# A change to a kernel

A Trainium2 kernel in Tile for eight cores. Each change is traced through the code before it is run; then its result is given, and at the end why.

## The inputs

From the reference program:

~~~python
kernel_name = 'mk_xattn_seq_d1_seqx_r2_80a393'
~~~

The reference program's inputs, by name, type and shape, before any split over the cores:

~~~text
x: bfloat16 [16, 512, 512]
ctx_1024: bfloat16 [16, 512, 512]
L0_xattn_Wq: bfloat16 [512, 512]
L0_xattn_bq: bfloat16 [512]
L0_xattn_Wk: bfloat16 [512, 512]
L0_xattn_bk: bfloat16 [512]
L0_xattn_Wv: bfloat16 [512, 512]
L0_xattn_bv: bfloat16 [512]
L0_xattn_Wo: bfloat16 [512, 512]
L0_xattn_bo: bfloat16 [512]
L0_xattn_ln1_g: bfloat16 [512]
L0_xattn_ln1_b: bfloat16 [512]
L0_xattn_W1: bfloat16 [512, 2048]
L0_xattn_b1: bfloat16 [2048]
L0_xattn_W2: bfloat16 [2048, 512]
L0_xattn_b2: bfloat16 [512]
L0_xattn_ln2_g: bfloat16 [512]
L0_xattn_ln2_b: bfloat16 [512]
~~~

## The kernel

This version passes the check below.

~~~python
from contextlib import ExitStack
import concourse.bass as bass
import concourse.tile as tile
from concourse import mybir
from concourse.libnrt import PhysicalAddress, get_dma_mask_from_physical, logical_to_physical_core_id
from concourse.masks import make_identity
BF = mybir.dt.bfloat16
F32 = mybir.dt.float32
I32 = mybir.dt.int32
AF = mybir.ActivationFunctionType
OP = mybir.AluOpType
ENG = mybir.EngineType
CORES = ("core_a", "core_b", "hbm")
SHIFT = 28.0
SCALE = 1.0 / (32.0 ** 0.5)
RL_LO = 1.7e-38
RL_HI = 1.6e32
VAR_HI = 1e30
ET_BUFS = 7
def input_shard_spec():
    return {"x": (CORES, None, None), "ctx_1024": (CORES, None, None)}
def kernel(tc, ins, outs):
    nc = tc.nc
    out = outs[0][:, :, :].rearrange("(r b) (n p) d -> r b n p d", b=2, p=128)
    x, cx = ins["x"], ins["ctx_1024"]
    W = {k: ins["L0_xattn_" + k] for k in
         ("Wq", "bq", "Wk", "bk", "Wv", "bv", "Wo", "bo", "ln1_g", "ln1_b", "W1", "b1", "W2", "b2", "ln2_g", "ln2_b")}
    with ExitStack() as es:
        P1 = es.enter_context(tc.sbuf_pool(name="const", bufs=1))
        PW = es.enter_context(tc.sbuf_pool(name="work", bufs=3))
        PD = es.enter_context(tc.psum_pool(name="ps_d", bufs=4))
        PS = es.enter_context(tc.psum_pool(name="ps_s", bufs=1))
        early = ExitStack()
        PX = early.enter_context(tc.sbuf_pool(name="early", bufs=1))
        ident = P1.tile([128, 128], BF, name="ident")
        make_identity(nc, ident[:])
        ctile = PX.tile([128, 4, 512], BF, name="ctile")
        cT = [PX.tile([128, 4, 512], BF, name=f"cT{b}") for b in range(2)]
        xT = [PX.tile([128, 4, 512], BF, name=f"xT{b}") for b in range(2)]
        xtile = [P1.tile([128, 4, 512], BF, name=f"xtile{b}") for b in range(2)]
        w = {k: (P1 if k == "Wo" else PX).tile([128, 4, 512], BF, name="w" + k) for k in ("Wq", "Wk", "Wv", "Wo")}
        w1 = P1.tile([128, 4, 2048], BF, name="w1")
        w2 = P1.tile([128, 16, 512], BF, name="w2")
        brow = P1.tile([32, 128], BF, name="brow")
        bc = {}
        def ld(t, src):
            nc.sync.dma_start(out=t[:], in_=src.rearrange("(n p) d -> p n d", p=128))
        def ldbc(k, eng):
            bc[k] = P1.tile([128, 512], BF, name="bc_" + k)
            eng.dma_start(out=bc[k][:], in_=W[k].rearrange("(o d) -> o d", o=1).broadcast_to([128, 512]))
        def ldT(dst, src):
            nc.sync.dma_start_transpose(out=dst[:], in_=src)
        def ldhalves(t, src):
            for i in range(2):
                nc.sync.dma_start(out=t[:, 2 * i:2 * i + 2, :],
                                  in_=src[256 * i:256 * i + 256].rearrange("(n p) d -> p n d", p=128))
        ldhalves(ctile, cx[0])
        ld(w["Wk"], W["Wk"])
        for i, k in enumerate(("bk", "bq", "ln1_g", "ln1_b")):
            nc.scalar.dma_start(out=brow[4 * i:4 * i + 4, :], in_=W[k].rearrange("(t p) -> t p", p=128))
        nc.scalar.dma_start(out=brow[16:32, :], in_=W["b1"].rearrange("(t p) -> t p", p=128))
        ldhalves(xtile[0], x[0])
        ld(w["Wq"], W["Wq"])
        ldbc("bv", nc.sync)
        ld(w["Wv"], W["Wv"])
        ldT(cT[1], cx[1])
        ldT(xT[1], x[1])
        ldbc("bo", nc.sync)
        ld(w["Wo"], W["Wo"])
        ld(xtile[1], x[1])
        for k in ("ln1_g", "ln1_b", "b2"):
            ldbc(k, nc.sync)
        nc.sync.dma_start(out=w1[:], in_=W["W1"].rearrange("(n p) d -> p n d", p=128))
        zero = P1.tile([128, 512], BF, name="zero")
        nc.vector.memset(zero[:], 0.0)
        onec = P1.tile([128, 1], BF, name="onec")
        nc.vector.memset(onec[:], 1.0)
        nshift = P1.tile([128, 1], F32, name="nshift")
        nc.vector.memset(nshift[:], -SHIFT)
        nhalf = P1.tile([128, 1], F32, name="nhalf")
        nc.vector.memset(nhalf[:], -0.5)
        mask = P1.tile([128, 128], BF, name="mask")
        mask0 = P1.tile([128, 128], BF, name="mask0")
        nc.gpsimd.memset(mask[:], 1.0)
        nc.gpsimd.affine_select(out=mask[:], in_=mask[:], pattern=[[1, 128]], compare_op=OP.is_gt,
                                fill=0.0, base=0, channel_multiplier=-1)
        nc.gpsimd.tensor_copy(mask0[:], mask[:])
        nc.gpsimd.memset(mask0[0:1, 0:1], 1.0)
        bcol = P1.tile([128, 32], F32, name="bcol")
        BK, BQ, G1, B1L, BF1 = 0, 4, 8, 12, 16
        V, qT, kT, cN = [], [], [], []
        for b in range(2):
            V.append(PX.tile([128, 4, 16, 33], BF, name=f"V{b}"))
            nc.gpsimd.memset(V[b][:, :, :, 32:33], 1.0)
            qT.append(PX.tile([128, 4, 512], BF, name=f"qT{b}"))
            kT.append(PX.tile([128, 4, 512], BF, name=f"kT{b}"))
            cN.append(P1.tile([128, 4, 512], BF, name=f"cN{b}"))
        rls = P1.tile([128, 8, 16], F32, name="rls")
        mvs = P1.tile([128, 8, 2], F32, name="mvs")
        x1T = [P1.tile([128, 4, 512], BF, name=f"x1T{b}") for b in range(2)]
        x1 = [P1.tile([128, 4, 512], BF, name=f"x1_{b}") for b in range(2)]
        hT = P1.tile([128, 16, 512], BF, name="hT")
        bcb2 = P1.tile([128, 512], BF, name="bcb2")
        last = {}
        def acc(dt=F32):
            return PD.tile([128, 512], dt, name="d")
        def transpose_one(dst, src, n, on_act=False):
            p = acc(BF)
            for t in range(4):
                nc.tensor.transpose(p[:, 128 * t:128 * t + 128], src[:, n, 128 * t:128 * t + 128], ident[:])
            o, i = dst[:, :, 128 * n:128 * n + 128], p[:].rearrange("p (t q) -> p t q", t=4)
            if on_act:
                nc.scalar.copy(o, i)
            else:
                nc.vector.tensor_copy(o, i)
        def proj(dst, wt, src, m, bias, on_act=False, cols=slice(0, 512)):
            p = acc()
            for t in range(4):
                nc.tensor.matmul(p[:, cols], lhsT=wt[:, t, 128 * m:128 * m + 128], rhs=src[:, t, cols],
                                 start=(t == 0), stop=(t == 3))
            if on_act:
                nc.scalar.activation(dst[:, m, cols], p[:, cols], AF.Identity, bias=bcol[:, bias + m:bias + m + 1])
            else:
                nc.vector.tensor_scalar(out=dst[:, m, cols], in0=p[:, cols], scalar1=bcol[:, bias + m:bias + m + 1],
                                        scalar2=None, op0=OP.add)
        def vproj(b, cT, n):
            p = acc()
            for t in range(4):
                nc.tensor.matmul(p[:], lhsT=cT[:, t, 128 * n:128 * n + 128], rhs=w["Wv"][:, t, :],
                                 start=(t == 0), stop=(t == 3))
            nc.vector.tensor_tensor(out=V[b][:, n, :, 0:32], in0=p[:].rearrange("p (h d) -> p h d", d=32),
                                    in1=bc["bv"][:].rearrange("p (h d) -> p h d", d=32), op=OP.add)
        ets = {}
        def score_step(b, items):
            ps = PS.tile([128, 4, 512], F32, name="s")
            e = PX.tile([128, 4, 512], BF, name="et", bufs=ET_BUFS)
            N = 0
            diag = []
            for g, kb, k in items:
                q0 = max(128 * kb, 256 * k)
                w_ = 256 * k + 256 - q0
                for j in range(4):
                    r = 32 * j
                    nc.tensor.matmul(ps[:, j, N:N + w_], lhsT=kT[b][r:r + 32, g, 128 * kb:128 * kb + 128],
                                     rhs=qT[b][r:r + 32, g, q0:q0 + w_], start=True, stop=True)
                if kb >= 2 * k:
                    diag.append((kb, e[:, :, N:N + 128]))
                ets[b, g, kb, k] = (e, N - q0)
                N += w_
            nc.scalar.activation(e[:, :, 0:N], ps[:, :, 0:N], AF.Exp, bias=nshift[:], scale=SCALE)
            def masks():
                for i, (kb, d) in enumerate(diag):
                    mk = mask0 if kb == 0 else mask
                    eng = nc.gpsimd if i == len(diag) - 1 else nc.vector
                    eng.tensor_tensor(out=d, in0=d, in1=mk[:].unsqueeze(1).broadcast_to([128, 4, 128]), op=OP.mult)
            return masks
        def av_half(b, g, k):
            pc = PD.tile([128, 512], F32, name="d")
            for q in range(2):
                qb = 2 * k + q
                for h in range(4):
                    o = pc[:, 132 * q + 33 * h:132 * q + 33 * h + 33]
                    seq = [x for x in (2, 3, 1, 0) if x <= qb]
                    for i, kb in enumerate(seq):
                        e, off = ets[b, g, kb, k]
                        off += 128 * qb
                        nc.tensor.matmul(o, lhsT=e[:, h, off:off + 128], rhs=V[b][:, kb, 4 * g + h, :],
                                         start=(i == 0), stop=(i == len(seq) - 1))
            pv = pc[:, 0:264].rearrange("p (s e) -> p s e", e=33)
            rl = rls[:, 4 * b + g, 8 * k:8 * k + 8]
            nc.vector.reciprocal(rl, pv[:, :, 32])
            nc.vector.tensor_tensor(out=cN[b][:, 2 * k:2 * k + 2, 128 * g:128 * g + 128].rearrange("p q (h d) -> p q h d", d=32),
                                    in0=pv[:, :, 0:32].rearrange("p (q h) d -> p q h d", h=4),
                                    in1=rl.rearrange("p (q h) -> p q h", h=4).unsqueeze(3).broadcast_to([128, 2, 4, 32]),
                                    op=OP.mult)
            if g == 3 and k == 0:
                nc.vector.memset(cN[b][0:1, 0, :], 0.0)
        def safe_attention(b):
            for h in range(16):
                g, r = h // 4, 32 * (h % 4)
                for qb in range(4):
                    nk = 128 * qb + 128
                    ps = PD.tile([128, 512], F32, name="d")
                    nc.tensor.matmul(ps[:, 0:nk], lhsT=qT[b][r:r + 32, g, 128 * qb:128 * qb + 128],
                                     rhs=kT[b][r:r + 32, g, 0:nk], start=True, stop=True)
                    sc = PW.tile([128, 512], F32, name="s1", bufs=4)
                    nc.vector.tensor_copy(sc[:, 0:nk], ps[:, 0:nk])
                    diag = sc[:, 128 * qb:nk]
                    if qb == 0:
                        nc.gpsimd.affine_select(out=diag[:, 1:128], in_=diag[:, 1:128], pattern=[[-1, 127]], compare_op=OP.is_gt,
                                                fill=-1e30, base=-1, channel_multiplier=1)
                    else:
                        nc.gpsimd.affine_select(out=diag, in_=diag, pattern=[[-1, 128]], compare_op=OP.is_gt,
                                                fill=-1e30, base=0, channel_multiplier=1)
                    m = PW.tile([128, 1], F32, name="fm")
                    nc.vector.reduce_max(m[:], sc[:, 0:nk], axis=mybir.AxisListType.X)
                    nc.vector.tensor_scalar(out=m[:], in0=m[:], scalar1=-SCALE, scalar2=None, op0=OP.mult)
                    e = PW.tile([128, 512], BF, name="fe", bufs=2)
                    nc.scalar.activation(e[:, 0:nk], sc[:, 0:nk], AF.Exp, bias=m[:], scale=SCALE)
                    pt = PD.tile([128, 512], BF, name="d")
                    for k in range(qb + 1):
                        nc.tensor.transpose(pt[:, 128 * k:128 * k + 128], e[:, 128 * k:128 * k + 128], ident[:])
                    eT = PW.tile([128, 512], BF, name="y")
                    nc.vector.tensor_copy(eT[:, 0:nk], pt[:, 0:nk])
                    pc = PD.tile([128, 512], F32, name="d")
                    for k in range(qb + 1):
                        nc.tensor.matmul(pc[:, 0:33], lhsT=eT[:, 128 * k:128 * k + 128], rhs=V[b][:, k, h, :],
                                         start=(k == 0), stop=(k == qb))
                    fr = PW.tile([128, 1], F32, name="fr")
                    nc.vector.reciprocal(fr[:], pc[:, 32:33])
                    nc.vector.tensor_scalar(out=cN[b][:, qb, 32 * h:32 * h + 32], in0=pc[:, 0:32],
                                            scalar1=fr[:], scalar2=None, op0=OP.mult)
            nc.vector.memset(cN[b][0:1, 0, :], 0.0)
        def rstd(mv):
            rs = PW.tile([128, 1], F32, name="rs", bufs=5)
            nc.vector.tensor_scalar(out=rs[:], in0=mv[:, 1:2], scalar1=1e-5, scalar2=None, op0=OP.add)
            last[ENG.Pool] = nc.gpsimd.tensor_tensor(out=rs[:], in0=rs[:], in1=nhalf[:], op=OP.pow)
            return rs
        ctxT = [P1.tile([128, 4, 512], BF, name="ctxT")] * 2
        def o_proj(b, n):
            p = acc()
            for t in range(4):
                last[ENG.PE] = nc.tensor.matmul(p[:], lhsT=ctxT[b][:, t, 128 * n:128 * n + 128], rhs=w["Wo"][:, t, :],
                                 start=(t == 0), stop=(t == 3))
            s = PW.tile([128, 512], F32, name="s1", bufs=4)
            nc.vector.tensor_tensor(out=s[:], in0=p[:], in1=xtile[b][:, n, :], op=OP.add)
            st = PW.tile([128, 6], F32, name="st", bufs=4)
            nc.vector.bn_stats(st[:], s[:])
            mv = mvs[:, 4 * b + n, :]
            last[ENG.DVE] = nc.vector.bn_aggr(mv, st[:])
            rs = rstd(mv)
            def norm():
                nc.vector.tensor_scalar(out=cN[b][:, n, :], in0=s[:], scalar1=mv[:, 0:1], scalar2=rs[:],
                                        op0=OP.subtract, op1=OP.mult)
            return norm
        def x_norm(b, n):
            xn = cN[b][:, n, :]
            pt = acc(BF)
            for t in range(4):
                nc.tensor.transpose(pt[:, 128 * t:128 * t + 128], xn[:, 128 * t:128 * t + 128], ident[:])
            for t in range(4):
                o, i = x1T[b][:, t, 128 * n:128 * n + 128], pt[:, 128 * t:128 * t + 128]
                if t % 2 and b == 1:
                    nc.scalar.activation(o, i, AF.Identity, bias=bcol[:, B1L + t:B1L + t + 1], scale=bcol[:, G1 + t:G1 + t + 1])
                else:
                    nc.vector.tensor_scalar(out=o, in0=i, scalar1=bcol[:, G1 + t:G1 + t + 1],
                                            scalar2=bcol[:, B1L + t:B1L + t + 1], op0=OP.mult, op1=OP.add)
        def x1_op(b, n):
            xn = cN[b][:, n, :]
            nc.gpsimd.tensor_tensor(out=x1[b][:, n, :], in0=xn, in1=bc["ln1_g"][:], op=OP.mult)
            nc.gpsimd.tensor_tensor(out=x1[b][:, n, :], in0=x1[b][:, n, :], in1=bcb2[:], op=OP.add)
        def out_proj(b):
            for n in range(4):
                transpose_one(ctxT[b], cN[b], n)
            for n in range(4):
                o_proj(b, n)()
            for n in range(4):
                x_norm(b, n)
            if b == 0:
                for n in range(4):
                    x1_op(b, n)
        def ffn1(b, m, lo=0, hi=512, on_act=True):
            p = acc()
            for t in range(4):
                nc.tensor.matmul(p[:, 0:hi - lo], lhsT=w1[:, t, 128 * m:128 * m + 128], rhs=x1T[b][:, t, lo:hi],
                                 start=(t == 0), stop=(t == 3))
            if on_act:
                last[ENG.Activation] = nc.scalar.activation(hT[:, m, lo:hi], p[:, 0:hi - lo], AF.Relu,
                                                            bias=bcol[:, BF1 + m:BF1 + m + 1])
            else:
                nc.vector.tensor_scalar(out=hT[:, m, lo:hi], in0=p[:, 0:hi - lo], scalar1=bcol[:, BF1 + m:BF1 + m + 1],
                                        scalar2=0.0, op0=OP.add, op1=OP.max)
        yos = {(0, n): P1.tile([128, 512], BF, name=f"yo0{n}") for n in range(4)}
        def ffn2_mm(p, n):
            for m in range(16):
                nc.tensor.matmul(p, lhsT=hT[:, m, 128 * n:128 * n + 128], rhs=w2[:, m, :],
                                 start=(m == 0), stop=(m == 15))
        def ffn2_ln(b, n, p):
            s = PW.tile([128, 512], F32, name="s1", bufs=4)
            nc.vector.tensor_tensor(out=s[:], in0=p, in1=x1[b][:, n, :], op=OP.add)
            st = PW.tile([128, 6], F32, name="st", bufs=4)
            nc.vector.bn_stats(st[:], s[:])
            mv = PW.tile([128, 2], F32, name="mv")
            nc.vector.bn_aggr(mv[:], st[:])
            rs = rstd(mv)
            y = PW.tile([128, 512], F32, name="y2")
            nc.vector.scalar_tensor_tensor(out=y[:], in0=s[:], scalar=mv[:, 0:1], in1=bc["ln2_g"][:],
                                           op0=OP.subtract, op1=OP.mult)
            nc.vector.scalar_tensor_tensor(out=yos[b, n][:], in0=y[:], scalar=rs[:], in1=bc["ln2_b"][:],
                                           op0=OP.mult, op1=OP.add)
        def T0(dst, src, n, a=False):
            return lambda: transpose_one(dst, src, n, a)
        def XB(b, n):
            return lambda: nc.gpsimd.tensor_tensor(out=xtile[b][:, n, :], in0=xtile[b][:, n, :], in1=bc["bo"][:], op=OP.add)
        def K(b, m, a=False):
            return lambda: proj(kT[b], w["Wk"], cT[b], m, BK, a)
        def Q(b, m, a=False):
            return lambda: proj(qT[b], w["Wq"], xT[b], m, BQ, a)
        def Qh(b, m, k):
            return lambda: proj(qT[b], w["Wq"], xT[b], m, BQ, False, slice(256 * k, 256 * k + 256))
        def Vp(b, n):
            return lambda: vproj(b, cT[b], n)
        def AV(b, g, k):
            return lambda: av_half(b, g, k)
        def Tn(b, n):
            return lambda: transpose_one(ctxT[b], cN[b], n)
        def DT(n):
            return lambda: nc.sync.dma_start_transpose(out=ctxT[0][:, :, 128 * n:128 * n + 128], in_=cN[0][:, n, :])
        def DX(n):
            return lambda: nc.sync.dma_start_transpose(out=x1T[0][:, :, 128 * n:128 * n + 128], in_=cN[0][:, n, :])
        def XS(k):
            def f():
                for t in range(4):
                    o = x1T[0][:, t, 256 * k:256 * k + 256]
                    nc.vector.tensor_scalar(out=o, in0=o, scalar1=bcol[:, G1 + t:G1 + t + 1],
                                            scalar2=bcol[:, B1L + t:B1L + t + 1], op0=OP.mult, op1=OP.add)
            return f
        def O(b, n):
            def f():
                norms[b, n] = o_proj(b, n)
            return f
        norms = {}
        def XN(b, n):
            return lambda: norms[b, n]()
        def X(b, n):
            return lambda: x_norm(b, n)
        def X1(n):
            return lambda: x1_op(0, n)
        def F(h, lo, hi, both=True):
            def f():
                for m in range(lo, hi):
                    ffn1(0, m, 256 * h, 256 * h + 256, not both or m % 2 == 1)
            return f
        def BB():
            nc.gpsimd.tensor_tensor(out=bcb2[:], in0=bc["ln1_b"][:], in1=bc["b2"][:], op=OP.add)
        def W2(i):
            return lambda: nc.sync.dma_start(out=w2[:, 4 * i:4 * i + 4, :],
                                             in_=W["W2"][512 * i:512 * i + 512].rearrange("(n p) d -> p n d", p=128))
        def LD2(k):
            return lambda: ldbc(k, nc.sync)
        slots = [
            [Q(0, 1), Vp(0, 0)], [Q(0, 2), Vp(0, 1)], [Q(0, 3), AV(0, 0, 0), Vp(0, 2)], [Vp(0, 3), AV(0, 1, 0), K(1, 0), XB(0, 0)],
            [AV(0, 2, 0), K(1, 1), AV(0, 3, 0), DT(0), DT(1), Qh(1, 0, 0), XB(0, 1)], [K(1, 2), Q(1, 1)],
            [K(1, 3), Q(1, 2)], [O(0, 0), O(0, 1), XN(0, 0), DX(0)], [Q(1, 3), XN(0, 1), DX(1), Vp(1, 0)],
            [Vp(1, 1), AV(0, 0, 1), Qh(1, 0, 1), XB(0, 2), W2(0), W2(1)], [Vp(1, 2), Vp(1, 3), XB(0, 3), XS(0), W2(2), W2(3)],
            [AV(0, 1, 1), F(0, 0, 3)], [AV(0, 2, 1), AV(0, 3, 1), DT(2), DT(3), F(0, 3, 5), LD2("ln2_g"), LD2("ln2_b")],
            [F(0, 5, 8), AV(1, 0, 0), AV(1, 1, 0)], [O(0, 2), AV(1, 2, 0), AV(1, 3, 0), F(0, 8, 9), XB(1, 0)],
            [O(0, 3), XN(0, 2), DX(2), F(0, 9, 11), XB(1, 1)],
            [F(0, 11, 13), XN(0, 3), DX(3), F(0, 13, 14)], [Tn(1, 0), Tn(1, 1), AV(1, 0, 1), F(0, 14, 16)],
            [XS(1), O(1, 0), F(1, 0, 2)], [O(1, 1), XN(1, 0), F(1, 2, 4)],
            [XN(1, 1), AV(1, 1, 1), F(1, 4, 7)],
        ]
        kv0, kv1 = [(0, 0), (1, 0)], [(2, 1), (3, 1)]
        def pack(p, q):
            return [[(0, *p), (0, *q), (1, *q)], [(1, *p), (2, *p)], [(2, *q), (3, *p), (3, *q)]]
        full = [[(g, 0, 1), (g, 1, 1)] for g in range(4)]
        h0, h1 = pack(*kv0), pack(*kv1)
        tail = [full[0], full[1], h1[0], full[2], h1[1], full[3], h1[2]]
        steps = [(0, it) for it in [[(g, *kv0[0]), (g, *kv0[1])] for g in range(4)] + tail] + [(1, it) for it in h0 + tail]
        with tc.manual_schedule(engines={ENG.PE, ENG.Pool, ENG.DVE, ENG.SP}):
            pw = PS.tile([128, 4, 512], F32, name="s")
            for _ in range(8):
                nc.tensor.matmul(pw[:, 0, :], lhsT=zero[:, 0:128], rhs=zero[:], start=True, stop=True)
            for n in range(4):
                T0(cT[0], ctile, n, n % 2 == 1)()
            pb = PD.tile([128, 512], BF, name="d")
            nc.tensor.transpose(pb[:, 0:32], brow[:], ident[0:32, 0:32])
            nc.vector.tensor_copy(bcol[:], pb[:, 0:32])
            K(0, 0, True)()
            T0(xT[0], xtile[0], 0)()
            T0(xT[0], xtile[0], 1, True)()
            K(0, 1, True)()
            T0(xT[0], xtile[0], 2)()
            T0(xT[0], xtile[0], 3, True)()
            K(0, 2)()
            Q(0, 0, True)()
            K(0, 3)()
            masks = lambda: None
            for i, fill in enumerate(slots):
                now = score_step(*steps[i])
                masks()
                masks = now
                for f in fill:
                    f()
            masks()
            F(1, 7, 9, False)()
            AV(1, 2, 1)()
            X(1, 0)()
            X(1, 1)()
            F(1, 9, 11, False)()
            AV(1, 3, 1)()
            XB(1, 2)()
            XB(1, 3)()
            BB()
            c1 = P1.tile([128, 128], F32, name="c1")
            nc.vector.tensor_scalar(out=c1[:], in0=rls[:].rearrange("p a b -> p (a b)"), scalar1=RL_LO, scalar2=None, op0=OP.is_ge)
            cnt = P1.tile([128, 2], F32, name="cnt")
            c2 = P1.tile([128, 128], F32, name="c2")
            nc.vector.scalar_tensor_tensor(out=c2[:], in0=rls[:].rearrange("p a b -> p (a b)"), scalar=RL_HI, in1=c1[:],
                                           op0=OP.is_le, op1=OP.mult, accum_out=cnt[:, 0:1])
            F(1, 11, 14, False)()
            Tn(1, 2)()
            Tn(1, 3)()
            F(1, 14, 15, False)()
            O(1, 2)()
            F(1, 15, 16, False)()
            for eng, ins in last.items():
                with tc.issue_after(ins.ins):
                    tc.mark_branch_hint_location("safe", "LikelyTaken", engines=(eng,))
            O(1, 3)()
            XN(1, 2)()
            XN(1, 3)()
            for n in range(4):
                X1(n)()
            p2 = PS.tile([128, 4, 512], F32, name="s")
            ffn2_mm(p2[:, 0, :], 0)
            X(1, 2)()
            X(1, 3)()
            c3 = P1.tile([128, 8], F32, name="c3")
            nc.vector.tensor_scalar(out=c3[:], in0=mvs[:, :, 1], scalar1=VAR_HI, scalar2=None, op0=OP.is_le)
            nc.vector.reduce_sum(cnt[:, 1:2], c3[:], axis=mybir.AxisListType.X)
            cntb = P1.tile([128, 2], BF, name="cntb")
            nc.vector.tensor_copy(cntb[:], cnt[:])
            ffn2_mm(p2[:, 1, :], 1)
            pf = PD.tile([128, 512], F32, name="d")
            nc.tensor.matmul(pf[0:1, 0:1], lhsT=cntb[:, 0:1], rhs=onec[:], start=True, stop=False)
            nc.tensor.matmul(pf[0:1, 0:1], lhsT=cntb[:, 1:2], rhs=onec[:], start=False, stop=True)
            bad = P1.tile([1, 1], I32, name="bad")
            flagged = nc.vector.tensor_scalar(out=bad[:], in0=pf[0:1, 0:1], scalar1=128 * 136 - 0.5, scalar2=None, op0=OP.is_lt)
            SEQS = (ENG.PE, ENG.Activation, ENG.DVE, ENG.Pool)
            flag = nc.values_load(bad[0:1, 0:1], engines=SEQS, min_val=0, max_val=1,
                                  skip_runtime_bounds_check_because="the value is the 0 or 1 of a comparison")
            for n in range(2, 4):
                ffn2_mm(p2[:, n, :], n)
        with tc.If(flag != 0, preferred_fallthrough_block=True, label="safe"):
            safe_attention(0)
            safe_attention(1)
            out_proj(0)
            out_proj(1)
            for m in range(16):
                ffn1(0, m)
            for n in range(4):
                ffn2_mm(p2[:, n, :], n)
        early.close()
        PR = es.enter_context(tc.sbuf_pool(name="recv", bufs=1))
        yos.update({(1, n): PR.tile([128, 512], BF, name=f"yo1{n}") for n in range(4)})
        recv = [PR.tile([128, 7, 512], BF, name=f"recv{i}") for i in range(8)]
        with tc.collective(replica_groups=[list(range(8))], shared_outs=[r[:] for r in recv], sems=8) as cc:
            def gather(sem, items, first=False):
                for arm in tc.SwitchCoreId([ENG.Pool, ENG.SP], n=512):
                    rank = arm.logical % 8
                    node = arm.node_id_4 if hasattr(arm, "node_id_4") else int(arm) // 128
                    if rank == 0:
                        if first:
                            cc.wait_entry_barrier(synchronizes=[r[:] for r in recv])
                        for b, n, c in items:
                            nc.sync.dma_start(out=out[0, b, n][:, c], in_=yos[b, n][:, c])
                        tot = 0
                        for s in range(1, 8):
                            src = logical_to_physical_core_id(arm.logical + s, node & 1, trn_type="TRN2")
                            tot += bin(get_dma_mask_from_physical(src, arm.pa.phys)).count("1")
                        cc.wait_inc(cc.sems[sem], tot * len(items), acquire=[recv[4 * b + n][:, :, c] for b, n, c in items])
                        for b, n, c in items:
                            nc.sync.dma_start(out=out[1:8, b, n].rearrange("r p d -> p r d")[:, :, c], in_=recv[4 * b + n][:, :, c])
                    else:
                        dst = logical_to_physical_core_id(arm.logical - rank, node & 1, trn_type="TRN2")
                        pa = PhysicalAddress.from_phys(dst)
                        mask_ = get_dma_mask_from_physical(arm.pa.phys, dst)
                        for b, n, c in items:
                            cc.remote_dma(recv[4 * b + n][:, rank - 1, c], yos[b, n][:, c], remote_sem=cc.sems[sem],
                                          pid=pa.pnc, routing_id=pa.rid, dma_engine_mask=mask_)
            ALL, LEFT, RIGHT = slice(0, 512), slice(0, 256), slice(256, 512)
            with tc.manual_schedule(engines={ENG.Pool}):
                ffn2_ln(0, 0, p2[:, 0, :])
                ffn2_ln(0, 1, p2[:, 1, :])
                gather(0, [(0, 0, ALL), (0, 1, ALL)], True)
                for n in range(2, 4):
                    ffn2_ln(0, n, p2[:, n, :])
                    gather(n - 1, [(0, n, ALL)])
                for n in range(4):
                    x1_op(1, n)
            for m in range(16):
                ffn1(1, m)
            for n in range(3):
                p = acc()
                ffn2_mm(p[:], n)
                ffn2_ln(1, n, p[:])
                gather(3 + n, [(1, n, ALL)])
            s = PW.tile([128, 512], F32, name="s1", bufs=4)
            st = PW.tile([128, 2, 6], F32, name="st2", bufs=1)
            for i, c in enumerate((LEFT, RIGHT)):
                p = acc()
                for m in range(16):
                    nc.tensor.matmul(p[:, 0:256], lhsT=hT[:, m, 384:512], rhs=w2[:, m, c], start=(m == 0), stop=(m == 15))
                nc.vector.tensor_tensor(out=s[:, c], in0=p[:, 0:256], in1=x1[1][:, 3, c], op=OP.add)
                nc.vector.bn_stats(st[:, i, :], s[:, c])
            mv = PW.tile([128, 2], F32, name="mv")
            nc.vector.bn_aggr(mv[:], st[:])
            rs = rstd(mv)
            y = PW.tile([128, 512], F32, name="y2")
            nc.vector.scalar_tensor_tensor(out=y[:], in0=s[:], scalar=mv[:, 0:1], in1=bc["ln2_g"][:],
                                           op0=OP.subtract, op1=OP.mult)
            for c in (LEFT, RIGHT):
                nc.vector.scalar_tensor_tensor(out=yos[1, 3][:, c], in0=y[:, c], scalar=rs[:], in1=bc["ln2_b"][:, c],
                                               op0=OP.mult, op1=OP.add)
            gather(6, [(1, 3, LEFT)])
            gather(7, [(1, 3, RIGHT)])
~~~

## The check

Each version is built for the chip and then run in the instruction-level simulator with its race detector on. The run must end, and the outputs must be finite and agree with the reference within bounds. A version can fail by a data race, a semaphore race, a deadlock, NaN or inf, wrong values, a read of memory that it has not written, or a refusal by the build. The simulator fills memory that was never written with NaN and refuses most reads of bytes that still belong to an earlier tile. Tile gives a tile its slot at its first write; tiles of one tag take their slots in the order in which the code first writes them, while other ready work may be reordered; a deadlock over slots is found when the kernel is built.

## Change 1, to the kernel above

~~~diff
--- before.py
+++ after.py
@@ -77,8 +77,6 @@
         nc.vector.memset(onec[:], 1.0)
         nshift = P1.tile([128, 1], F32, name="nshift")
         nc.vector.memset(nshift[:], -SHIFT)
-        nhalf = P1.tile([128, 1], F32, name="nhalf")
-        nc.vector.memset(nhalf[:], -0.5)
         mask = P1.tile([128, 128], BF, name="mask")
         mask0 = P1.tile([128, 128], BF, name="mask0")
         nc.gpsimd.memset(mask[:], 1.0)
@@ -213,8 +211,7 @@
             nc.vector.memset(cN[b][0:1, 0, :], 0.0)
         def rstd(mv):
             rs = PW.tile([128, 1], F32, name="rs", bufs=5)
-            nc.vector.tensor_scalar(out=rs[:], in0=mv[:, 1:2], scalar1=1e-5, scalar2=None, op0=OP.add)
-            last[ENG.Pool] = nc.gpsimd.tensor_tensor(out=rs[:], in0=rs[:], in1=nhalf[:], op=OP.pow)
+            last[ENG.Pool] = nc.gpsimd.tensor_scalar(out=rs[:], in0=mv[:, 1:2], scalar1=1e-5, scalar2=-0.5, op0=OP.add, op1=OP.pow)
             return rs
         ctxT = [P1.tile([128, 4, 512], BF, name="ctxT")] * 2
         def o_proj(b, n):
@@ -446,7 +443,7 @@
         yos.update({(1, n): PR.tile([128, 512], BF, name=f"yo1{n}") for n in range(4)})
         recv = [PR.tile([128, 7, 512], BF, name=f"recv{i}") for i in range(8)]
         with tc.collective(replica_groups=[list(range(8))], shared_outs=[r[:] for r in recv], sems=8) as cc:
-            def gather(sem, items, first=False):
+            def gather(sem, items, first=False, split=False):
                 for arm in tc.SwitchCoreId([ENG.Pool, ENG.SP], n=512):
                     rank = arm.logical % 8
                     node = arm.node_id_4 if hasattr(arm, "node_id_4") else int(arm) // 128
@@ -459,15 +456,19 @@
                         for s in range(1, 8):
                             src = logical_to_physical_core_id(arm.logical + s, node & 1, trn_type="TRN2")
                             tot += bin(get_dma_mask_from_physical(src, arm.pa.phys)).count("1")
-                        cc.wait_inc(cc.sems[sem], tot * len(items), acquire=[recv[4 * b + n][:, :, c] for b, n, c in items])
-                        for b, n, c in items:
+                        if not split:
+                            cc.wait_inc(cc.sems[sem], tot * len(items), acquire=[recv[4 * b + n][:, :, c] for b, n, c in items])
+                        for i, (b, n, c) in enumerate(items):
+                            if split:
+                                cc.wait_inc(cc.sems[sem + i], tot, acquire=[recv[4 * b + n][:, :, c]])
                             nc.sync.dma_start(out=out[1:8, b, n].rearrange("r p d -> p r d")[:, :, c], in_=recv[4 * b + n][:, :, c])
                     else:
                         dst = logical_to_physical_core_id(arm.logical - rank, node & 1, trn_type="TRN2")
                         pa = PhysicalAddress.from_phys(dst)
                         mask_ = get_dma_mask_from_physical(arm.pa.phys, dst)
-                        for b, n, c in items:
-                            cc.remote_dma(recv[4 * b + n][:, rank - 1, c], yos[b, n][:, c], remote_sem=cc.sems[sem],
+                        for i, (b, n, c) in enumerate(items):
+                            cc.remote_dma(recv[4 * b + n][:, rank - 1, c], yos[b, n][:, c],
+                                          remote_sem=cc.sems[sem + i * split],
                                           pid=pa.pnc, routing_id=pa.rid, dma_engine_mask=mask_)
             ALL, LEFT, RIGHT = slice(0, 512), slice(0, 256), slice(256, 512)
             with tc.manual_schedule(engines={ENG.Pool}):
@@ -481,27 +482,30 @@
                     x1_op(1, n)
             for m in range(16):
                 ffn1(1, m)
-            for n in range(3):
+            for n in range(2):
                 p = acc()
                 ffn2_mm(p[:], n)
                 ffn2_ln(1, n, p[:])
                 gather(3 + n, [(1, n, ALL)])
-            s = PW.tile([128, 512], F32, name="s1", bufs=4)
-            st = PW.tile([128, 2, 6], F32, name="st2", bufs=1)
-            for i, c in enumerate((LEFT, RIGHT)):
-                p = acc()
-                for m in range(16):
-                    nc.tensor.matmul(p[:, 0:256], lhsT=hT[:, m, 384:512], rhs=w2[:, m, c], start=(m == 0), stop=(m == 15))
-                nc.vector.tensor_tensor(out=s[:, c], in0=p[:, 0:256], in1=x1[1][:, 3, c], op=OP.add)
-                nc.vector.bn_stats(st[:, i, :], s[:, c])
-            mv = PW.tile([128, 2], F32, name="mv")
-            nc.vector.bn_aggr(mv[:], st[:])
-            rs = rstd(mv)
-            y = PW.tile([128, 512], F32, name="y2")
-            nc.vector.scalar_tensor_tensor(out=y[:], in0=s[:], scalar=mv[:, 0:1], in1=bc["ln2_g"][:],
-                                           op0=OP.subtract, op1=OP.mult)
-            for c in (LEFT, RIGHT):
-                nc.vector.scalar_tensor_tensor(out=yos[1, 3][:, c], in0=y[:, c], scalar=rs[:], in1=bc["ln2_b"][:, c],
-                                               op0=OP.mult, op1=OP.add)
-            gather(6, [(1, 3, LEFT)])
-            gather(7, [(1, 3, RIGHT)])
+            for n in range(2, 4):
+                s = PW.tile([128, 512], F32, name="s1", bufs=4)
+                st = PW.tile([128, 2, 6], F32, name="st2", bufs=2)
+                for i, c in enumerate((LEFT, RIGHT)):
+                    p = acc()
+                    for m in range(16):
+                        nc.tensor.matmul(p[:, 0:256], lhsT=hT[:, m, 128 * n:128 * n + 128], rhs=w2[:, m, c],
+                                         start=(m == 0), stop=(m == 15))
+                    nc.vector.tensor_tensor(out=s[:, c], in0=p[:, 0:256], in1=x1[1][:, n, c], op=OP.add)
+                    nc.vector.bn_stats(st[:, i, :], s[:, c])
+                mv = PW.tile([128, 2], F32, name="mv")
+                nc.vector.bn_aggr(mv[:], st[:])
+                rs = rstd(mv)
+                y = PW.tile([128, 512], F32, name="y2")
+                for c in (LEFT, RIGHT) if n == 3 else (ALL,):
+                    nc.vector.scalar_tensor_tensor(out=y[:, c], in0=s[:, c], scalar=mv[:, 0:1], in1=bc["ln2_g"][:, c],
+                                                   op0=OP.subtract, op1=OP.mult)
+                    nc.vector.scalar_tensor_tensor(out=yos[1, n][:, c], in0=y[:, c], scalar=rs[:], in1=bc["ln2_b"][:, c],
+                                                   op0=OP.mult, op1=OP.add)
+                if n == 2:
+                    gather(5, [(1, 2, ALL)])
+            gather(6, [(1, 3, LEFT), (1, 3, RIGHT)], split=True)
~~~

### Trace

1. Hunks in order.
 - Constants: `nhalf` and its memset go (one `const` tile).
 - `rstd`: DVE add plus Pool `pow` become one Pool `tensor_scalar` (add 1e-5, pow -0.5) from `mv[:, 1:2]` to `rs`; `last[ENG.Pool]` is still set.
 - `gather`: new `split`; semaphore index `sem + i * split`; one wait per item when split.
 - Tail: the plain loop covers n = 0, 1; n = 2, 3 use the two-half form with PSUM tag `d`, `s1`, `st2` (bufs 1 to 2), `mv`, `rs`, `y2`. The scale and shift run by half for n = 3. `gather(5)` sits in the loop; one split `gather(6)` replaces gathers 6 and 7.

2. Does anything still name `nhalf`? Its only reader was the old `in1=nhalf[:]` in `rstd`, and that line is replaced. The name is gone cleanly.

3. Is the new `rstd` operand legal and written? GpSimd cannot touch PSUM by the Trainium skill's PSUM page. Here `mv` is `mvs[:, 4 * b + n, :]` in `const` or a `work` tile, and `rs` is in `work`, so all are SBUF. `mv[:, 1:2]` is a [128, 1] fp32 operand starting at byte 8k + 4, element aligned. Both scalars are fp32 immediates. `pow` already ran on this engine as `tensor_tensor`; whether the two-op scalar form has any limit there the Trainium skill does not say, and nothing printed refuses it.

4. Who writes the variance before Pool reads it? `nc.vector.bn_aggr(mv, st[:])` writes both columns on DVE immediately before `rstd(mv)`. The old reader of `mv` was DVE itself; the new one is Pool, so a cross-engine wait is needed. Tile tracks the access through the tile and emits the wait. Next, `rs` is written by Pool and read by DVE in `norm` or `scalar_tensor_tensor`, as one more tracked edge. The removed DVE op carried no other wait: `rs` slot reuse (bufs 5) is now guarded at the Pool write against the earlier DVE readers, which Tile records as accessors. The values are unchanged: (var + 1e-5)^-0.5.

5. Can Pool's manual order close a cycle through the new edge? In the first part, `O(0, 0), O(0, 1), XN(0, 0)` gives Pool rstd(0,0), rstd(0,1). Each waits for its own `bn_aggr`, which needs PE and DVE work placed earlier. The number of live `rs` is at most two or three: O(1,1) is issued before XN(1,1), O(1,2) before O(1,3), then XN(1,2), XN(1,3). Five slots suffice. In the tail, Pool order is rstd(0,0), rstd(0,1), gather 0, rstd(0,2), gather 1, and so on, the same places as before. The `last` loop runs after `O(1, 2)`, so Pool's hint is tied to that new instruction, which is already emitted. No cycle forms.

6. Does the safe branch lose anything? `out_proj` calls `o_proj(b, n)()` there, so Pool reads `mvs` inside the `If` after the rewriting `bn_aggr`. `mvs` is also read by `c3` earlier on DVE, which is before the branch. The order holds.

7. Do the unsplit gathers change? With `split=False`, `i * split` is 0, so `gather(0, [two items], True)` sends both on sems[0] and waits once for 2·tot. gathers 1, 2, 3, 4 and 5 have one item each: n = 2, 3 of batch 0 use 1, 2; batch 1 uses 3, 4, then `gather(5, [(1, 2, ALL)])`. Each index appears once.

8. Can the split waits be met by wrong increments? For `gather(6, ..., split=True)`, item 0 (LEFT) uses sems[6] and item 1 (RIGHT) uses sems[7]; eight semaphores exist, so 7 is in range. Each of seven senders issues one LEFT DMA with sems[6] and one RIGHT with sems[7]. `tot` sums the mask bits over the seven sources, one item's worth, and each wait asks for `tot`. The DMA page warns of transfers sharing a semaphore filling each other's count; here each half has its own. The counts agree exactly.

9. Does the receive copy follow its wait? The first trip waits on 6 with `acquire=[recv[7][:, :, 0:256]]`, then copies that slice out; the second waits on 7 acquiring columns 256:512, then copies those. The acquire names exactly the bytes read. Seven ranks fill indices 0 to 6 of the middle dim, all of them. The local `out[0, 1, 3]` stores of both halves precede the waits and need only `yos`. One arm now needs both halves before it runs in full, a delay rather than a dependency of peers on rank 0. No circular wait results.

10. Tail loop by hand. n = 2: LEFT accumulates 16 matmuls with hT columns 256:384 into p columns 0:256, 1 KiB of a 2 KiB bank; DVE adds `x1[1][:, 2, 0:256]` and takes stats into `st[:, 0, :]`. RIGHT does the same into the next `d` slot and `st[:, 1, :]`. Both 256-wide halves are equal, so aggregation gives the mean and variance of 512. `y` is formed over ALL, `yos[1, 2]` over ALL, then gather 5. n = 3: hT 384:512; y LEFT, yos LEFT, y RIGHT, yos RIGHT. Each `yos` half reads only the `y` half just written. No unwritten column is read.

11. Do slots or banks collide? The tail takes `d` slots in turn: one each for n = 0 and 1, then two for each of n = 2, 3, out of four. Each is read by DVE promptly, so reuse waits end. `p2` keeps the other four banks. `s1` takes 4 slots, `y2` 3, `mv` 3, `st2` 2, each with finishing readers. The PSUM collision rule is met because a bank's PE writes precede its DVE read by a tracked edge.

12. Space per partition, small tiles rounded to 32 bytes. `const` before: 106,400. `work` before: s1 8,192, y2 6,144, y 3,072, fe 2,048, small ones 640, total 20,096. `early`: seven-slot `et` 28,672, V 8,448, the rest 49,152, total 86,272. Together 212,768 against about 208 KiB. The change takes 32 (`nhalf`) and adds 64 (second `st2`): 212,800, leaving little. `recv` with `yo1`, 61,440, fits in the space of `early`. Tight, but inside.

13. Weighing. The riskiest new access is the rank 0 copy of the RIGHT half, closed by `cc.wait_inc(cc.sems[sem + i], tot, acquire=[recv[4 * b + n][:, :, c]])`. The remaining doubts are the Pool two-op scalar form and the tight space, neither shown to fail. The forecast is a pass.

Verdict before the run: it passes the check (chance of passing: 87 in 100).

### Result

The version was refused by the build.

~~~text
AssertionError: tensor_scalar on nc.gpsimd: op0=add and op1=pow must each be one of bypass, add, subtract, mult, max, min, is_equal, is_gt, is_ge, is_le, is_lt, the Pool engine's TENSOR_SCALAR op set (neuron-cc: NCC_IXCG966 "Instruction engine check failed (Pool)"; a bit-vector op pair is a Vector-engine-only form there, NCC_IBIR766). not_equal and the bit-vector ops run on nc.vector.tensor_scalar; divide, pow, mod and abs_max on neither engine's tensor_scalar
~~~

## Trying a fix

The build refuses `tensor_scalar` on `nc.gpsimd` with `op0=add` and `op1=pow`: its list for the Pool engine has add and lacks pow, and it says neither engine's `tensor_scalar` takes pow. The only such call is in `rstd`, where change 1 folded the add of 1e-5 and the power -0.5 into one instruction. Moving that call to `nc.vector` would therefore not help. The kernel that passes ran pow as a Pool `tensor_tensor` against `nhalf`, so the power needs that form and a written [128, 1] tile of -0.5, which the change also removed. The add is in the list and can stay on Pool, reading `mv[:, 1:2]`, so `rstd` still has no DVE instruction. No other printed Pool call uses pow.

~~~diff
--- before.py
+++ after.py
@@ -78,4 +78,6 @@
         nshift = P1.tile([128, 1], F32, name="nshift")
         nc.vector.memset(nshift[:], -SHIFT)
+        nhalf = P1.tile([128, 1], F32, name="nhalf")
+        nc.vector.memset(nhalf[:], -0.5)
         mask = P1.tile([128, 128], BF, name="mask")
         mask0 = P1.tile([128, 128], BF, name="mask0")
@@ -212,5 +214,6 @@
         def rstd(mv):
             rs = PW.tile([128, 1], F32, name="rs", bufs=5)
-            last[ENG.Pool] = nc.gpsimd.tensor_scalar(out=rs[:], in0=mv[:, 1:2], scalar1=1e-5, scalar2=-0.5, op0=OP.add, op1=OP.pow)
+            nc.gpsimd.tensor_scalar(out=rs[:], in0=mv[:, 1:2], scalar1=1e-5, scalar2=None, op0=OP.add)
+            last[ENG.Pool] = nc.gpsimd.tensor_tensor(out=rs[:], in0=rs[:], in1=nhalf[:], op=OP.pow)
             return rs
         ctxT = [P1.tile([128, 4, 512], BF, name="ctxT")] * 2
~~~

Add is in the Pool list, and the pow line is the one that the passing kernel built. Both instructions stand on Pool in order and touch the same partitions of `rs`. Restoring `nhalf` costs 32 bytes: 212,800 becomes 212,832 against about 208 KiB. The refusal came before the split gather and the tail loop were tried, so a fault there may still show; the counts and slots recounted in the trace speak against one. Chance of passing: 86 in 100.

The patched version passed the check.

The run confirms that Pool takes a `tensor_scalar` with the add alone, followed by `tensor_tensor` with pow, and that the split gather and tail loop pass; the patched version was not run on a chip. It does not confirm a figure for the spare bytes. The patch cures the fault. It gives up the single Pool instruction in `rstd`; the add could also stand on `nc.vector`, where the kernel above has it.

## Why change 1 failed

The rule that decides the case is in the message: each op of a Pool `tensor_scalar` has to be in that instruction's own op set, whatever the engine accepts in another instruction. Before the change, the `nhalf` tile and the `tensor_tensor` form kept the power outside that rule, and the add stood alone in a DVE instruction. The refused call is likely first reached through `O(0, 0)`, since the message names no call site.

On a chip. The build refuses this version, so no program exists and nothing reaches a chip.

The trace in hindsight. Step 3 went wrong. It noted that "`pow` already ran on this engine as `tensor_tensor`" and closed with "nothing printed refuses it". Absence of a refusal was taken as permission, and the legality of an op in one instruction was carried to another instruction.

The printed code held a hint: the passing `rstd` spends a constant tile `nhalf` filled with -0.5 to give `pow` a tensor exponent, while constants of its `tensor_scalar` calls, such as 1e-5 and `-SCALE`, go in as immediates. That detour suggests, without proving it, that the immediate form is unavailable. Step 13 named the form as a doubt but ranked the RIGHT-half receive copy as riskier.

Steps 8 and 9 treat `cc.wait_inc` as a wait that executes. By default it only declares the count, and this core's later reads and writes of the `acquire=` buffers wait for it; the pairing of counts in step 8 still holds, and the patched version passed with it.

To carry over. When a change puts an op into a Pool `tensor_scalar`, check the op against that instruction's own allowed set; `pow` is in neither engine's. A constant tile that feeds an exponent in the passing code is a sign that the immediate form may be refused.
